# Loading the node features in seven pieces during round 0, with the three-way bf16 split moved to later segments

A Trainium2 kernel in raw Bass, reviewed for correctness before it was run.

## The reference

~~~python
import numpy as np
import jax
import jax.numpy as jnp
def _softmax(x, axis=-1):
    return jax.nn.softmax(x, axis=axis)
def _gelu(x):
    return jax.nn.gelu(x, approximate=True)
def _silu(x):
    return jax.nn.silu(x)
def _sigmoid(x):
    return jax.nn.sigmoid(x)
def _layernorm(x, axis=-1, eps=1e-05):
    m = jnp.mean(x, axis=axis, keepdims=True)
    v = jnp.var(x, axis=axis, keepdims=True)
    return (x - m) / jnp.sqrt(v + eps)
def _scatter_add(tgt, idx, src, axis=0):
    return tgt.at[idx].add(src)
def _segment_sum(src, seg, n):
    return jax.ops.segment_sum(src, seg, n)
kernel_name = 'mk_gnn_resnorm_d1_gnn_r8_9c3e14'
def setup_inputs(seed: int=0):
    np.random.seed(seed)
    _w = jnp.asarray
    def _rec_inputs():
        import jax
        import jax.numpy as jnp
        _gk = jax.random.key(seed)
        x = -0.0008691 + 1 * jax.random.normal(jax.random.fold_in(_gk, 1), (6250, 128), jnp.float32)
        _s = jax.random.randint(jax.random.fold_in(_gk, 2), (100000,), 0, 6250, jnp.int32)
        _d = jax.random.randint(jax.random.fold_in(_gk, 3), (100000,), 0, 6250, jnp.int32)
        _loop = jnp.arange(6250, dtype=jnp.int32)
        src = jnp.concatenate([_s, _d, _loop])
        dst = jnp.concatenate([_d, _s, _loop])
        _o = jnp.argsort(dst, stable=True)
        src = src[_o]
        dst = dst[_o]
        edge_attr_128 = -8.513e-05 + 0.999844 * jax.random.normal(jax.random.fold_in(_gk, 12), (206250, 128), jnp.float32)
        return (x, src, dst, edge_attr_128)
    x, src, dst, edge_attr_128 = _rec_inputs()
    def _L0_gnn_setup():
        import jax, jax.numpy as jnp
        import numpy as np
        N_NODES = 1250
        N_EDGES = 80000
        D = 128
        key = jax.random.key(seed)
        ks = jax.random.split(key, 10)
        sc = 1.0 / np.sqrt(D)
        return {'node_features': jax.random.normal(ks[0], (N_NODES, D), jnp.float32), 'edge_features': jax.random.normal(ks[1], (N_EDGES, D), jnp.float32), 'src': jax.random.randint(ks[2], (N_EDGES,), 0, N_NODES), 'dst': jax.random.randint(ks[3], (N_EDGES,), 0, N_NODES), 'W_node': jax.random.normal(ks[4], (D, D), jnp.float32) * sc, 'b_node': jnp.zeros((D,), jnp.float32), 'W_edge': jax.random.normal(ks[5], (D, D), jnp.float32) * sc, 'b_edge': jnp.zeros((D,), jnp.float32), 'W_msg': jax.random.normal(ks[6], (D, D), jnp.float32) * sc, 'b_msg': jnp.zeros((D,), jnp.float32)}
    _L0_gnn_all = _L0_gnn_setup()
    _L0_gnn_in = {k: v for k, v in _L0_gnn_all.items() if k in ('W_node', 'b_node', 'W_edge', 'b_edge', 'W_msg', 'b_msg')}
    del _L0_gnn_all
    return {'x': x, 'src': src, 'dst': dst, 'edge_attr_128': edge_attr_128, 'L0_gnn_W_node': _L0_gnn_in['W_node'], 'L0_gnn_b_node': _L0_gnn_in['b_node'], 'L0_gnn_W_edge': _L0_gnn_in['W_edge'], 'L0_gnn_b_edge': _L0_gnn_in['b_edge'], 'L0_gnn_W_msg': _L0_gnn_in['W_msg'], 'L0_gnn_b_msg': _L0_gnn_in['b_msg']}
def reference(x, src, dst, edge_attr_128, L0_gnn_W_node, L0_gnn_b_node, L0_gnn_W_edge, L0_gnn_b_edge, L0_gnn_W_msg, L0_gnn_b_msg):
    import jax
    import jax.numpy as jnp
    def _L0_gnn_ref(node_features, edge_features, src, dst, W_node, b_node, W_edge, b_edge, W_msg, b_msg):
        import jax, jax.numpy as jnp
        import numpy as np
        N_NODES = 1250
        N_EDGES = 80000
        D = 128
        h = node_features @ W_node.T + b_node
        e = edge_features @ W_edge.T + b_edge
        msg = h[src] + e
        msg = msg @ W_msg.T + b_msg
        n = node_features.shape[0]
        s = jax.ops.segment_sum(msg, dst, num_segments=n)
        deg = jax.ops.segment_sum(jnp.ones(dst.shape, msg.dtype), dst, num_segments=n)
        return s / jnp.maximum(deg, 1.0)[:, None]
    x = _layernorm(x + _L0_gnn_ref(x, edge_attr_128, src, dst, L0_gnn_W_node, L0_gnn_b_node, L0_gnn_W_edge, L0_gnn_b_edge, L0_gnn_W_msg, L0_gnn_b_msg), axis=-1)
    return x
_drawn_inputs = setup_inputs
def setup_inputs(seed=0):
    import zlib
    import numpy as np
    out = dict(_drawn_inputs(seed))
    spreads = {'L0_gnn_b_node': (0.0, 0.1), 'L0_gnn_b_edge': (0.0, 0.1), 'L0_gnn_b_msg': (0.0, 0.1)}
    factors = {}
    for name, (base, spread) in spreads.items():
        noise = np.random.default_rng([zlib.crc32(name.encode()), seed]).standard_normal(out[name].shape)
        drawn = base * np.exp(spread * noise) if base else spread * noise
        out[name] = jnp.asarray(drawn.astype(out[name].dtype))
    for name, factor in factors.items():
        out[name] = (out[name] * factor).astype(out[name].dtype)
    return out
~~~

## The kernel before

This version passed the check below.

Parts that the change does not touch are left out, as marked.

~~~python
from contextlib import ExitStack
import concourse.bass as bass
from concourse import mybir
ALU = mybir.AluOpType
ACT = mybir.ActivationFunctionType
AX = mybir.AxisListType
F32 = mybir.dt.float32
BF16 = mybir.dt.bfloat16
I32 = mybir.dt.int32
P = 128
D = 128
EPS = 1e-5
CH = 1024
J = CH // P
W = 64
WN = 2
WE = 125
NB = 250
PB = NB // WN
BATCH = 25
SEGS = PB // BATCH
FILL = 5
FILLS = BATCH // FILL
HOT_CUTS = (0, 2, FILLS)
ROW = 550
A_ROUND, B_ROUND = 4, 8
SEG_CHUNKS = [[("A", 0), ("B", 0), ("B", 1)], [("A", 1), ("B", 2), ("B", 3)], [("A", 2), ("B", 4), ("B", 5)],
              [("A", 3), ("B", 6)], [("B", 7)]]
PER_ROUND = A_ROUND + B_ROUND
EDGE_SLOTS = 4
SPLIT_B = (1, 3, 5, 7)
PART_SLOTS = 2
ONEHOT_SLOTS = 3
GATHER_SLOTS = 2
CHUNK_BANKS = 3
M_BANKS = 4
SPAN = 5
ACT_SHARE = 2
SPLIT_BLOCKS = 7
def gnn_layer(nc, x, src, dst, edge_attr, w_node, b_node, w_edge, b_edge, w_msg, b_msg, out):
    N = x.shape[0]
    E = edge_attr.shape[0]
    NFULL = E // CH
    OWN = NFULL * CH
    REPEATED = CH - (E - OWN)
    NCH = NFULL + 1
    GROUPS = N // NB
    SPANS = GROUPS // SPAN
    ROUNDS = (2 * GROUPS + 1) // 3
    G0 = GROUPS - ROUNDS
    CA = A_ROUND * ROUNDS
    LAST_B = NCH - CA - B_ROUND * (ROUNDS - 1)
    PAIRS = (ROUNDS - 3) // 2
    XB = -(-N // P)
    KEYS = WN * XB
    KPAD = -(-KEYS // 4) * 4
    WINDOWS = -(-N // W)
    NP = WINDOWS * W
    NROW = E // ROW
    T1 = NCH - P
    assert N % NB == 0 and NB % WN == 0 and FILL * KEYS <= 512
    assert 1 <= LAST_B <= B_ROUND and G0 == 1 + PAIRS, (ROUNDS, G0, LAST_B)
    assert CA <= P and CA * CH * N >= (G0 * NB + 50) * E
    assert GROUPS % SPAN == 0
    assert E % ROW == 0 and E % WE == 0 and NROW <= 512 and WE <= P
    with ExitStack() as ctx:
        def sb(name, shape, dt=F32):
            return ctx.enter_context(nc.sbuf_tensor(name, shape, dt))
        def psum(name):
            return ctx.enter_context(nc.psum_tensor(name, [P, 512], F32))
        def sem(name):
            return ctx.enter_context(nc.semaphore(name))
        sums = sb("sums", [P, 2, NP])
        x_parts = sb("x_parts", [P, 3, XB, D], BF16)
        COUNTS = XB * NB
        region = sb("region", [P, COUNTS // 2 + max(COUNTS // 2, WN * GROUPS * D, XB * D)])
        degree = sb("degree", [PB, WN * GROUPS])
        captured = sb("captured", [P, 2 + ROUNDS])
        HALF = COUNTS // 2
        slot0, slot1 = region[:, 0:HALF], region[:, HALF:]
        counts = [region[:, k * HALF:(k + 1) * HALF].bitcast(BF16).rearrange("p (b n) -> p b n", b=XB) for k in range(2)]
        place = [0]
        def early(n, dt=F32):
            at = place[0]
            place[0] += n
            assert place[0] <= HALF
            return region[:, at:at + n].bitcast(dt) if dt != F32 else region[:, at:at + n]
        dst_nat = early(2 * CH, I32).rearrange("p (t e) -> p t e", t=2)
        rel_nat = early(CH, BF16).rearrange("p (t e) -> p t e", t=2)
# ... lines 90 to 96 left out
        scratch = early(NROW)
        x_raw = slot1[:, 0:XB * D]
        resid = slot1[0:PB, 0:WN * GROUPS * D].rearrange("p (k d) -> p k d", d=D)
        edges = sb("edges", [P, EDGE_SLOTS, J, D])
# ... lines 101 to 267 left out
        def at_least(eng, s, n):
            if not isinstance(n, int) or n > 0:
                eng.wait_ge(s, n)
        def in_turn(eng, count, step):
            step(0, 0, 0, False)
            step(1, 0, 1, False)
# ... lines 274 to 287 left out
        def chunk_id(m, kind, n):
            return m * A_ROUND + n if kind == "A" else m * B_ROUND + n + CA
        def after(m, last, pos, ahead):
            flat = [c for seg in chunks_of(last) for c in seg]
# ... lines 292 to 294 left out
            if last:
                return None
            kind, n, _ = [c for seg in chunks_of(False) for c in seg][pos + ahead - len(flat)]
            return m + 1, kind, n
        TURN_POS = 9
        assert (TURN_POS + CHUNK_BANKS - 1) % CHUNK_BANKS == CHUNK_BANKS - 1 and PER_ROUND % CHUNK_BANKS == 0
        SPLIT_POS = [pos for seg in chunks_of(False) for kind, n, pos in seg if kind == "B" and n in SPLIT_B]
# ... lines 302 to 308 left out
        A_POS = [pos for seg in chunks_of(False) for kind, n, pos in seg if kind == "A"]
        BLOCK_CUTS = [XB * s // SEGS for s in range(SEGS + 1)]
        def rows_before(half, odd):
            return half * 3 + (4 if odd else 2)
        block = ctx.enter_context(nc.Block())
        @block.sync
        def _(sp):
# ... lines 316 to 330 left out
            for w, a in enumerate((b_node, b_edge)):
                sp.dma_start(bias_col[:, w:w + 1], a.rearrange("(d a) -> d a", a=1)).then_inc(small_in, 16)
            sp.dma_start(bias_m[:, :], b_msg.rearrange("(a d) -> a d", a=1)).then_inc(small_in, 16)
            def load(m, half, odd, last):
                for seg in chunks_of(last):
                    for kind, n, pos in seg:
                        t = m * PER_ROUND + pos
                        k = pos % EDGE_SLOTS
                        at_least(sp, chunk_done, t - EDGE_SLOTS + 1)
                        final = last and kind == "B" and n == LAST_B - 1
                        if isinstance(m, int) and m == 0 and pos == 2:
                            sp.wait_ge(row_counted, 1)
                        if isinstance(m, int) and m == 0 and pos == 3:
                            sp.wait_ge(win_in[0], 32)
                        sp.dma_start(edges[:, k, :, :], edge_last if final else edge_rows[chunk_id(m, kind, n)]).then_inc(edge_in[k], 16)
                        if isinstance(m, int) and m == 0 and pos == 3:
                            sp.dma_start(src_col[:, A_ROUND:CA, :], src[A_ROUND * CH:CA * CH].rearrange("(c p j) -> p c j", p=P, j=J)).then_inc(src_in, 16)
                            sp.wait_ge(x_zeroed, 1)
                            whole = N // P
                            sp.dma_start(x_raw[:, 0:whole * D].rearrange("p (b d) -> p b d", d=D), x[0:whole * P, :].rearrange("(b p) d -> p b d", p=P)).then_inc(x_raw_in, 16)
                            sp.dma_start(x_raw[0:N - whole * P, whole * D:XB * D], x[whole * P:N, :]).then_inc(x_raw_in, 16)
            in_turn(sp, ROUNDS, load)
            sp.wait_ge(x_mm, ROUNDS - 1)
            sp.dma_start(resid.rearrange("p (g h) d -> p g h d", h=WN), x_pairs).then_inc(resid_in, 16)
            sp.wait_ge(flag_ready, 1)
            flag = sp.value_load(flag_int[0:1, 0:1], min_val=0, max_val=1)
            with sp.If(flag > 0):
                sp.wait_ge(resid_biased, SPANS + 1)
                sp.dma_start(resid.rearrange("p (g h) d -> p g h d", h=WN), x_pairs).then_inc(fb_resid_in, 16)
                def fb_load(c, edge_part, dst_part, src_part):
                    sp.wait_ge(fb_chunk_done, c + 1)
                    sp.dma_start(edges[:, 0, :, :], edge_part).then_inc(fb_edge_in, 16)
                    sp.dma_start(fb_dst_int, dst_part.rearrange("a (p j) -> p (a j)", j=J)).then_inc(fb_col_in, 16)
                    sp.dma_start(fb_src_int, src_part.rearrange("a (p j) -> p (a j)", j=J)).then_inc(fb_col_in, 16)
                    sp.dma_start(fb_row_int, dst_part.to_broadcast([PB, CH])).then_inc(fb_row_in, 16)
                with sp.Fori(0, NFULL) as c:
                    fb_load(c, edge_rows[c], dst_chunks[bass.ds(c, 1), :], src_chunks[bass.ds(c, 1), :])
                fb_load(NFULL, edge_last, dst[E - CH:E].rearrange("(a e) -> a e", a=1), src[E - CH:E].rearrange("(a e) -> a e", a=1))
            with sp.Fori(0, SPANS - 1) as s:
# ... lines 370 to 378 left out
        def _(pool):
# ... lines 380 to 386 left out
            def gather(slot, columns, copied, copied_value, done):
# ... lines 388 to 390 left out
                for j in range(J):
                    pool.indirect_dma_start(out=gathered[:, slot, j, :], out_offset=None, in_=x[:, :],
                                            in_offset=bass.IndirectOffsetOnAxis(ap=src_idx[:, slot, j:j + 1], axis=0)).then_inc(done, 16)
            def gather_chunk(m, n):
                slot = n % GATHER_SLOTS
                if n >= GATHER_SLOTS:
                    at_least(pool, chunk_done, m * PER_ROUND + A_POS[n - GATHER_SLOTS] + 1)
                else:
                    at_least(pool, chunk_done, (m - 1) * PER_ROUND + A_POS[A_ROUND + n - GATHER_SLOTS] + 1)
                pass_waits()
                gather(slot, src_col[:, bass.ds(m * A_ROUND + n, 1), :].rearrange("p a j -> p (a j)"), idx_copied,
                       m * A_ROUND + n + 1, x_in[slot])
            def search_row(job, group):
# ... lines 404 to 407 left out
                pass_waits()
                pool.indirect_dma_start(out=rows[:, :], out_offset=None, in_=dst.rearrange("(r e) -> r e", e=ROW),
                                        in_offset=bass.IndirectOffsetOnAxis(ap=row_idx[:, 0:1], axis=1)).then_inc(row_in, 16)
            def load_windows(kind, number, arrays):
                pool.wait_ge(start_ready[kind], number + 1)
                pass_waits()
                for to, array in arrays:
                    pool.indirect_dma_start(out=to[:, :], out_offset=None, in_=array.rearrange("(r e) -> r e", e=WE),
                                            in_offset=bass.IndirectOffsetOnAxis(ap=start_int[kind][:, 0:1], axis=1)).then_inc(win_in[kind], 16)
            def step(m, half, odd, last):
                job = rows_before(half, odd)
                for s in range(SEGS):
# ... lines 420 to 468 left out
        def _(pe):
# ... lines 470 to 490 left out
            def chunk(m, kind, n, pos, last):
# ... lines 492 to 500 left out
                if is_split(kind, n):
# ... lines 502 to 504 left out
                    parts = (halves(edges[:, k, :, :])[1], upper, lower)
                    for p, part in enumerate(parts):
                        for j in range(J):
                            mm = pe.matmul(chunk_ps[pos % CHUNK_BANKS][:, W:2 * W], part[:, j, :], onehot_bf(pos % ONEHOT_SLOTS)[:, j, :],
                                           start=(p == 0 and j == 0), stop=(p == len(parts) - 1 and j == J - 1))
                    mm.then_inc(chunk_done, 1)
# ... lines 511 to 518 left out
            def turn_keys(m):
                pe.wait_ge(keys_ready, m + 1)
                if not (isinstance(m, int) and m == 0):
                    pe.wait_ge(chunk_added, (m - 1) * PER_ROUND + TURN_POS)
                turned = turn_ps[:, :].bitcast(BF16)
                pe.transpose(turned[0:WE, 0:PB], row_bf[:, :], ident_bf[0:PB, 0:PB])
                pe.transpose(turned[0:WE, P:P + PB], key_bf[:, :], ident_bf[0:PB, 0:PB]).then_inc(keys_turned, 1)
            def count_batch(m, s):
                for f in range(FILLS):
# ... lines 528 to 531 left out
                    if fill >= M_BANKS:
                        pe.wait_ge(bank_moved, m * (SEGS * FILLS) + (fill - M_BANKS + 1))
                    else:
                        before = max(q for q in range(SEGS * FILLS) if q % M_BANKS == bank)
                        at_least(pe, bank_moved, (m - 1) * (SEGS * FILLS) + (before + 1))
# ... lines 537 to 541 left out
            def apply_x(g, odd, s):
                if s == 0:
                    pe.wait_ge(bank_moved, (g + 1) * (SEGS * FILLS))
                    at_least(pe, x_added, g)
                for b in range(BLOCK_CUTS[s], BLOCK_CUTS[s + 1]):
                    for part in range(3):
                        mm = pe.matmul(x_ps[:, 0:NB], x_parts[:, part, b, :], counts[odd][:, b, :],
                                       start=(b == 0 and part == 0), stop=(b == XB - 1 and part == 2))
                if s == SEGS - 1:
                    mm.then_inc(x_mm, 1)
            def step(m, half, odd, last):
                first = isinstance(m, int) and m == 0
                for s, seg in enumerate(chunks_of(last)):
                    for kind, n, pos in seg:
                        chunk(m, kind, n, pos, last)
                        if first and pos == 1:
                            turn_keys(0)
                        if pos == TURN_POS and not last:
                            turn_keys(m + 1)
                    count_batch(m, s)
                    if isinstance(m, int) and m == 1 and s == 0:
                        pe.wait_ge(x_lo, XB // SPLIT_BLOCKS)
                    if not first:
                        apply_x(m - 1, 1 - odd, s)
            in_turn(pe, ROUNDS, step)
            pe.wait_ge(caps_ready, 1)
            sums_of = chunk_ps[0]
            pe.wait_ge(chunk_added, NCH)
            pe.matmul(sums_of[0:1, 0:2], ones[:, 0:1], captured[:, 0:2], start=True, stop=True)
            pe.matmul(sums_of[0:1, 2:3], ones[0:CA, 0:1], captured[0:CA, 0:1], start=True, stop=True)
            pe.matmul(sums_of[0:1, 3:3 + ROUNDS], ones[0:PB, 0:1], captured[0:PB, 2:2 + ROUNDS], start=True, stop=True)
            pe.matmul(sums_of[0:1, 64:64 + WN * GROUPS], ones[0:PB, 0:1], degree[:, :], start=True, stop=True).then_inc(caps_summed, 1)
            for s in range(SEGS):
                apply_x(ROUNDS - 1, 0, s)
            pe.wait_ge(flag_ready, 1)
            flag = pe.value_load(flag_int[0:1, 0:1], min_val=0, max_val=1)
            with pe.If(flag > 0):
                with pe.Fori(0, NCH) as c:
                    with pe.Fori(0, WINDOWS) as w:
                        pe.wait_ge(fb_edge_in, (c + 1) * 16)
# ... lines 582 to 584 left out
            def apply_weights(g, i):
                if i != 1:
                    pe.wait_ge(applied_moved, g + 1 if i == 0 else g)
                for k in range(2):
                    mm = pe.matmul(count_ps[i % 2][:, 0:NB], w_both[:, k, :], sums[:, k, bass.ds(g * NB, NB)], start=(k == 0), stop=(k == 1))
                mm.then_inc(applied_mm, 1)
            def turn_applied(g, i):
                pe.wait_ge(applied_moved, g + 2)
                if i != 1:
                    pe.wait_ge(resid_ready, (g + 1 if i == 0 else g) * WN)
                for h in range(WN):
                    mm = pe.transpose(count_ps[2 + i % 2][0:PB, h * D:(h + 1) * D], applied[i % 2][:, h:NB:WN], ident[:, :])
# ... lines 597 to 605 left out
        def _(dve):
# ... lines 607 to 612 left out
            dve.memset(captured[:, :], 0.0)
            link(dve.memset(x_raw[:, (XB - 1) * D:XB * D], 0.0))
            dve.sem_inc(x_zeroed, 1)
            dve.wait_ge(consts, 5)
            dve.tensor_scalar(node_half[:, :], window_node[:, :], -0.5, None, ALU.add).then_inc(half_ready, 1)
            dve.tensor_scalar(ident[:, :], iota_we[:, :], iota_p[:, 0:1], None, ALU.is_equal).then_inc(ident_ready, 1)
            dve.tensor_scalar(ident_bf[:, :], iota_we[:, :], iota_p[:, 0:1], None, ALU.is_equal).then_inc(ident_ready, 1)
            dve.wait_ge(firsts_in, 48)
            dve.tensor_copy(scratch[0:1, :], firsts_int[:, :]).then_inc(firsts_ready, 1)
            link(dve.tensor_scalar(base_int[:, :], chunk_firsts, float(NP - W), 0.0, ALU.min, ALU.max))
            dve.wait_ge(dst_in, 96)
            dve.tensor_scalar(is_last[:, :], iota_p[:, :], float(T1 - 1), 1.0e5, ALU.is_equal, ALU.mult)
# ... lines 625 to 658 left out
            def find_start(job, kind, group):
                dve.wait_ge(row_counted, job + 1)
                dve.scalar_tensor_tensor(start_tmp[:, :], sign_sum[:, :], 0.5, row_middle[:, bass.ds(group, 1)], ALU.mult, ALU.add).then_inc(start_step, 1)
                dve.wait_ge(start_step, job * 2 + 1)
                dve.tensor_scalar(start[kind][:, :], start_tmp[:, :], float(E - WE), 0.0, ALU.min, ALU.max).then_inc(start_step, 1)
                dve.wait_ge(start_step, job * 2 + 2)
                dve.tensor_copy(start_int[kind][:, :], start[kind][:, :]).then_inc(start_ready[kind], 1)
# ... lines 666 to 669 left out
            def make_keys(m, jobs):
                group = m + G0
                dve.wait_ge(win_in[0], (m + 1) * 32)
                at_least(dve, keys_turned, m)
                dve.tensor_scalar(src_block[:, :], win_src[:, :], 7, None, ALU.logical_shift_right).then_inc(key_step, 1)
                dve.tensor_scalar(src_row[:, :], win_src[:, :], P - 1, None, ALU.bitwise_and).then_inc(key_step, 1)
                at_least(dve, degree_step, jobs * WN)
                dve.tensor_scalar(rel_key[:, :], win_dst[0][:, :], window_node[:, bass.ds(group, 1)], float(XB), ALU.subtract, ALU.mult).then_inc(key_step, 1)
                dve.tensor_scalar(early_edge[:, :], iota_we[0:PB, 0:WE], start[0][:, 0:1], float(CA * CH), ALU.add, ALU.is_lt).then_inc(key_step, 1)
                dve.wait_ge(key_step, m * 6 + 4)
# ... lines 680 to 683 left out
            def count_keys(m, jobs):
                count_degree(0, m + G0, XB)
                dve.wait_ge(degree_step, jobs * WN + WN)
                dve.wait_ge(keys_ready, m + 1)
                dve.tensor_scalar(held[:, WN, :], key_bf[:, :], 0.0, None, ALU.is_ge).then_inc(keys_used, 1)
                dve.wait_ge(keys_used, m * 2 + 1)
                dve.scalar_tensor_tensor(held[:, WN, :], key_bf[:, :], float(KEYS), held[:, WN, :], ALU.is_lt, ALU.mult,
                                         accum_out=captured[0:PB, bass.ds(m + 2, 1)]).then_inc(keys_used, 1)
                dve.wait_ge(keys_used, m * 2 + 2)
            def only_degrees(k, jobs):
                dve.wait_ge(win_in[1], (k + 1) * 16)
                at_least(dve, degree_step, jobs * WN)
                dve.tensor_scalar(rel_key[:, :], win_dst[1][:, :], window_node[:, bass.ds(k, 1)], None, ALU.subtract).then_inc(only_step, 1)
                dve.wait_ge(only_step, k + 1)
                count_degree(1, k, 1)
            def degrees_before(half, odd):
                return half * 3 + (3 if odd else 1)
            def make_hots(m, odd, s):
                if s == 0:
# ... lines 703 to 713 left out
            def make_onehot(m, kind, n, pos):
                t = m * PER_ROUND + pos
                at_least(dve, chunk_done, t - ONEHOT_SLOTS + 1)
                rel = rel_col[:, bass.ds(chunk_id(m, kind, n), 1), :]
                to = onehot_bf(pos % ONEHOT_SLOTS) if is_split(kind, n) else onehot[:, pos % ONEHOT_SLOTS, :, :]
                dve.tensor_tensor(to, iota_bf[:, 0:W].rearrange("p (a w) -> p a w", a=1).to_broadcast([P, J, W]),
                                  rel.rearrange("p a j -> p j a").to_broadcast([P, J, W]), ALU.is_equal).then_inc(onehot_ready, 1)
            def split_edges(m, n, pos):
                index = SPLIT_B.index(n)
                part_slot, k = index % PART_SLOTS, pos % EDGE_SLOTS
                if index >= PART_SLOTS:
                    before = m * PER_ROUND + SPLIT_POS[index - PART_SLOTS] + 1
                else:
                    before = (m - 1) * PER_ROUND + SPLIT_POS[max(i for i in range(len(SPLIT_B)) if i % PART_SLOTS == part_slot)] + 1
                at_least(dve, chunk_done, before)
# ... lines 729 to 733 left out
                dve.tensor_tensor(lower, rest, upper, ALU.subtract).then_inc(split_ready, 1)
            def add_chunk(m, kind, n, pos, groups_added):
                t = m * PER_ROUND + pos
                at = dve.value_load(base_int[0:1, bass.ds(chunk_id(m, kind, n), 1)], min_val=0, max_val=NP - W)
                at_least(dve, chunk_added, t)
                if kind == "A":
                    at_least(dve, x_added, groups_added)
                dve.wait_ge(chunk_done, t + 1)
                k0, kn = (0, 2) if kind == "A" else (1, 1)
                to = sums[:, k0:2, bass.ds(at, W)]
                dve.tensor_tensor(to, to, chunk_ps[pos % CHUNK_BANKS][:, k0 * W:2 * W].rearrange("p (k w) -> p k w", k=kn), ALU.add).then_inc(chunk_added, 1)
            def add_group(g, chunks):
                at_least(dve, chunk_added, chunks)
                dve.wait_ge(x_mm, g + 1)
                to = sums[:, 0, bass.ds((g + G0) * NB, NB)]
                dve.tensor_tensor(to, to, x_ps[:, 0:NB], ALU.add).then_inc(x_added, 1)
            def split_rest(to, part, seen, signal):
                wide = SPLIT_BLOCKS * D
                for k in range(XB // SPLIT_BLOCKS):
                    dve.wait_ge(seen, k + 1)
                    dve.tensor_tensor(to(k), x_raw[:, k * wide:(k + 1) * wide],
                                      x_parts[:, part, k * SPLIT_BLOCKS:(k + 1) * SPLIT_BLOCKS, :].rearrange("p b d -> p (b d)"),
                                      ALU.subtract).then_inc(signal, 1)
            def step(m, half, odd, last):
                first = isinstance(m, int) and m == 0
                second = isinstance(m, int) and m == 1
                groups_added = m - 1 if not (first or second) else 0
                for s, seg in enumerate(chunks_of(last)):
                    for kind, n, pos in seg:
                        if pos == 1 and not first and not second:
                            add_group(m - 2, m * PER_ROUND)
                        if pos > 0:
                            back = [c for sg in chunks_of(last) for c in sg][pos - 1]
                            add_chunk(m, back[0], back[1], back[2], groups_added)
                        elif not first:
                            back = [c for sg in chunks_of(False) for c in sg][-1]
                            add_chunk(m - 1, back[0], back[1], back[2], groups_added)
                        ahead = after(m, last, pos, ONEHOT_SLOTS - 1)
                        if ahead is not None:
                            am, akind, an = ahead
                            flat = pos + ONEHOT_SLOTS - 1
                            over = flat >= PER_ROUND and not last
                            make_onehot(am, akind, an, flat - PER_ROUND if over else flat)
                            if is_split(akind, an):
                                split_edges(am, an, flat)
                    if s < SEGS - 1:
                        make_hots(m, odd, s + 1)
                    elif not last:
                        make_hots(m + 1, 1 - odd, 0)
                    if s == 0 and odd:
                        only_degrees(half, degrees_before(half, 1) - 1)
                    if s == 1 and not last:
                        make_keys(m + 1, degrees_before(half, odd))
                    if s == 4 and not last:
                        count_keys(m + 1, degrees_before(half, odd))
                    if s == 2 and not odd and not last:
                        find_start(rows_before(half, 0), 1, half)
                    if s == 3 and not last:
                        find_start(rows_before(half, odd) + (0 if odd else 1), 0, m + (G0 + 2))
                    if first and s == 1:
                        split_rest(lambda k: x_raw[:, k * SPLIT_BLOCKS * D:(k + 1) * SPLIT_BLOCKS * D], 0, x_hi, x_rest)
                    if first and s == 3:
                        split_rest(lambda k: x_parts[:, 2, k * SPLIT_BLOCKS:(k + 1) * SPLIT_BLOCKS, :].rearrange("p b d -> p (b d)"), 1, x_mid, x_lo)
            make_onehot(0, "A", 0, 0)
            make_onehot(0, "B", 0, 1)
            link(dve.memset(sums[:, 1, :], 0.0))
            find_start(0, 0, G0)
            count_captured()
            make_keys(0, 0)
            count_keys(0, 0)
            find_start(1, 0, G0 + 1)
            dve.wait_ge(rows_before_ready, GROUPS + 1)
            row_starts(0, G0)
            row_starts(G0 + 2, GROUPS + 1)
            make_hots(0, 0, 0)
            dve.wait_ge(sums_zeroed, 1)
            in_turn(dve, ROUNDS, step)
            flat = [c for sg in chunks_of(True) for c in sg]
            add_chunk(ROUNDS - 1, *flat[-1], ROUNDS - 2)
            dve.wait_ge(degree_step, GROUPS * WN)
# ... lines 814 to 818 left out
            link(dve.tensor_reduce(totals[:, 2:3], chunk_ps[0][0:1, 64:64 + WN * GROUPS], AX.X, ALU.add))
            link(dve.tensor_scalar(totals[:, 0:3], totals[:, 0:3], float(E), None, ALU.not_equal))
            link(dve.tensor_reduce(totals[:, 3:4], totals[:, 0:3], AX.X, ALU.max))
            dve.tensor_copy(flag_int[:, :], totals[:, 3:4]).then_inc(flag_ready, 1)
            dve.tensor_scalar(has_edge[:, :], degree[:, :], 1.0, None, ALU.min).then_inc(has_edge_ready, 1)
            add_group(ROUNDS - 2, NCH)
            dve.wait_ge(x_added, ROUNDS - 1)
# ... lines 826 to 829 left out
            with dve.If(flag > 0):
# ... lines 831 to 835 left out
                def fb_chunk(c, last):
                    dve.wait_ge(fb_col_in, (c + 1) * 32)
                    dve.tensor_copy(fb_rel, fb_dst_int).then_inc(fb_moved, 1)
                    if last:
                        dve.wait_ge(fb_moved, c * (WINDOWS + 1) + 1)
                        dve.tensor_scalar(fb_pos, iota_p[:, 0:1].to_broadcast([P, J]), float(J), None, ALU.mult).then_inc(fb_chain, 1)
                        dve.wait_ge(fb_chain, 3)
                        dve.tensor_tensor(fb_pos, fb_pos, iota_we[:, 0:J], ALU.add).then_inc(fb_chain, 1)
# ... lines 844 to 848 left out
                    with dve.Fori(0, WINDOWS) as w:
# ... lines 850 to 853 left out
                        dve.wait_ge(fb_onehot, n + 1)
                        dve.tensor_scalar(fb_rel, fb_rel, -float(W), None, ALU.add).then_inc(fb_moved, 1)
                        dve.wait_ge(fb_mm, n + 1)
                        to = sums[:, :, bass.ds(w * W, W)]
# ... lines 858 to 871 left out
                for h in range(WN):
                    dve.tensor_scalar(fb_node.rearrange("p (g h) -> p g h", h=WN)[:, :, h], window_node[:, 0:GROUPS], float(h), None, ALU.add).then_inc(fb_chain2, 1)
                dve.wait_ge(fb_chain2, WN)
                with dve.Fori(0, NFULL) as c:
                    fb_chunk(c, False)
                fb_chunk(NFULL, True)
                dve.tensor_scalar(has_edge[:, :], degree[:, :], 1.0, None, ALU.min).then_inc(fb_has_edge_ready, 1)
                dve.wait_ge(fb_resid_biased, SPANS + 1)
            dve.sem_inc(applied_moved, 1)
            dve.sem_inc(applied_turned, 1)
            dve.sem_inc(resid_ready, WN)
            dve.sem_inc(sums_ready, 1)
            link(dve.tensor_scalar(recip[:, :], degree[:, :], 1.0, None, ALU.max))
            link(dve.reciprocal(recip[:, :], recip[:, :]))
            def add_message(g, i):
# ... lines 887 to 899 left out
            def make_variance(s):
# ... lines 901 to 906 left out
                dve.wait_ge(var_step, s * 7 + 3)
                dve.tensor_scalar(gap, gap, 0.5, None, ALU.mult).then_inc(var_step, 1)
                dve.tensor_scalar(var, var, 1.0 / D, EPS, ALU.mult, ALU.add).then_inc(var_step, 1)
                dve.tensor_scalar(mu, mu, 0.5, None, ALU.mult).then_inc(var_step, 1)
                dve.wait_ge(var_step, s * 7 + 6)
                dve.tensor_tensor(gap, gap, gap, ALU.mult).then_inc(var_step, 1)
                dve.wait_ge(var_step, s * 7 + 7)
                dve.tensor_tensor(var, var, gap, ALU.add).then_inc(var_ready, 1)
            def make_scale(s):
# ... lines 916 to 918 left out
                dve.scalar_tensor_tensor(columns(shift, s), columns(mean, s), -1.0, columns(rstd, s), ALU.mult, ALU.mult).then_inc(shift_ready, 1)
            def span_stats(s, first):
                dve.wait_ge(resid_biased, s + 2)
                for i in range(SPAN):
                    add_message(s * SPAN + i, i)
                    if i == 2 and not first:
                        make_scale(s - 1)
                    if i > 0:
                        take_stats(s * SPAN + (i - 1))
                take_stats(s * SPAN + (SPAN - 1))
                make_variance(s)
            span_stats(0, True)
            with dve.Fori(0, SPANS - 1) as s:
                span_stats(s + 1, False)
            make_scale(SPANS - 1)
            for i in range(ACT_SHARE, SPAN * WN):
                k = (SPANS - 1) * SPAN * WN + i
                dve.tensor_scalar(resid[:, k, :], resid[:, k, :], mean[:, k:k + 1], rstd[:, k:k + 1], ALU.subtract, ALU.mult).then_inc(dve_y_ready, 1)
        @block.scalar
        def _(act):
            def round_part(part, seen, signal):
                wide = SPLIT_BLOCKS * D
                for k in range(XB // SPLIT_BLOCKS):
                    if seen is not None:
                        act.wait_ge(seen, k + 1)
                    act.copy(x_parts[:, part, k * SPLIT_BLOCKS:(k + 1) * SPLIT_BLOCKS, :].rearrange("p b d -> p (b d)"),
                             x_raw[:, k * wide:(k + 1) * wide]).then_inc(signal, 1)
            def count_row(job, group):
                act.wait_ge(row_in, (job + 1) * 16)
                at_least(act, start_step, job * 2)
                act.activation(row_signs[:, :], rows[:, :], ACT.Sign, bias=node_half[:, bass.ds(group, 1)], scale=-1.0,
                               accum_out=sign_sum[:, :]).then_inc(row_counted, 1)
            def spread_keys(m, odd):
                act.wait_ge(keys_turned, m + 1)
                turned = turn_ps[:, :].bitcast(BF16)
                at_least(act, bank_filled, (m - 1) * (SEGS * FILLS))
                for four, at in ((row4, 0), (key4, P)):
                    ins = act.copy(four[0:WE, odd, :, :], turned[0:WE, at:at + PB].rearrange("p (w a) -> p w a", a=1).to_broadcast([WE, PB, 4]))
                ins.then_inc(keys_spread, 1)
            def move_bank(m, odd, fill):
                act.wait_ge(bank_filled, m * (SEGS * FILLS) + (fill + 1))
                act.copy(counts[odd][:, :, fill * FILL * WN:(fill + 1) * FILL * WN],
                         count_ps[fill % M_BANKS][:, 0:FILL * KEYS].rearrange("p (n b) -> p b n", b=XB)).then_inc(bank_moved, 1)
            def step(m, half, odd, last):
                first = isinstance(m, int) and m == 0
                for s in range(SEGS):
                    if s == 0:
                        at_least(act, x_mm, m - 1)
                    if s == 1 and first:
                        act.wait_ge(x_raw_in, 32)
                        round_part(0, None, x_hi)
                    if s == 2 and first:
                        round_part(1, x_rest, x_mid)
                    if s == 0 and isinstance(m, int) and m == 1:
                        act.wait_ge(x_lo, XB // SPLIT_BLOCKS)
                    if s == 2 and not odd and not last:
                        count_row(rows_before(half, 0), half)
                    if s == 3 and not last:
                        spread_keys(m + 1, 1 - odd)
                        count_row(rows_before(half, odd) + (0 if odd else 1), m + (G0 + 2))
                    for f in range(FILLS):
                        move_bank(m, odd, s * FILLS + f)
            def count_samples(groups, before):
                for k, g in enumerate(groups):
                    at_least(act, rows_before_ready, before + k)
                    act.activation(row_signs[:, 0:NROW], firsts[0:PB, :], ACT.Sign, bias=node_half[:, g:g + 1], scale=-1.0,
                                   accum_out=row_count[:, g:g + 1]).then_inc(rows_before_ready, 1)
            act.wait_ge(firsts_spread, 1)
            act.copy(firsts, count_ps[2][:, 0:NROW]).then_inc(firsts_copied, 1)
            act.wait_ge(firsts_copied, 1)
            act.wait_ge(half_ready, 1)
            others = [g for g in range(GROUPS + 1) if g not in (G0, G0 + 1)]
            count_samples((G0, G0 + 1), 0)
            count_samples(others[:len(others) // 2], 2)
# ... lines 993 to 1000 left out
            act.wait_ge(prologue_done, 1)
            in_turn(act, ROUNDS, step)
            def move_applied(s, i):
                g = s * SPAN + i
                act.wait_ge(applied_mm, g + 1)
                if i != 1:
                    act.wait_ge(applied_turned, g + 1 if i == 0 else g)
                act.copy(applied[i % 2], count_ps[i % 2][:, 0:NB]).then_inc(applied_moved, 1)
            def take_roots(s):
# ... lines 1010 to 1018 left out
            for s in range(SPANS + 1):
                for i in range(SPAN):
                    if s < SPANS:
                        move_applied(s, i)
                    if s > 0 and i == 1:
                        take_roots(s - 1)
                    behind = s - 1 if i > 2 else s - 2
                    if 0 <= behind < SPANS - 1:
                        normalize(behind, *((i - 3) * WN, (i - 2) * WN) if i > 2 else ((i + 2) * WN, (i + 3) * WN))
            normalize(SPANS - 1, 0, ACT_SHARE)
_INS = ["x", "src", "dst", "edge_attr_128", "L0_gnn_W_node", "L0_gnn_b_node", "L0_gnn_W_edge", "L0_gnn_b_edge",
        "L0_gnn_W_msg", "L0_gnn_b_msg"]
def kernel(**inputs):
# ... lines 1032 to 1037 left out
    for name in _INS:
        a = _np.ascontiguousarray(inputs[name])
        arrays[f"in_{name}_dram"] = a
        args.append(nc.dram_tensor(f"in_{name}_dram", a.shape, _mybir.dt.from_np(a.dtype), kind="ExternalInput").ap())
    out = nc.dram_tensor("out_dram", inputs["x"].shape, _mybir.dt.float32, kind="ExternalOutput").ap()
# ... lines 1043 to 1046 left out
~~~

## The change

The single large load of `x` into `x_raw` is cut into `PIECES` block groups, one issued behind each edge load at positions 3 to 9 of round 0, so that it no longer delays the edge stream. The scalar engine rounds each piece to bf16 as soon as that piece has arrived instead of waiting for all of `x`. The high, middle and low split steps move to segments 3 and 4 of round 0, which still finishes them before round 1 needs `x_parts` and the memory under `x_raw`.

~~~diff
--- before.py
+++ after.py
@@ -51,8 +51,9 @@
     CA = A_ROUND * ROUNDS
     LAST_B = NCH - CA - B_ROUND * (ROUNDS - 1)
     PAIRS = (ROUNDS - 3) // 2
     XB = -(-N // P)
+    PIECES = XB // SPLIT_BLOCKS
     KEYS = WN * XB
     KPAD = -(-KEYS // 4) * 4
     WINDOWS = -(-N // W)
     NP = WINDOWS * W
@@ -345,11 +346,15 @@
                         sp.dma_start(edges[:, k, :, :], edge_last if final else edge_rows[chunk_id(m, kind, n)]).then_inc(edge_in[k], 16)
                         if isinstance(m, int) and m == 0 and pos == 3:
                             sp.dma_start(src_col[:, A_ROUND:CA, :], src[A_ROUND * CH:CA * CH].rearrange("(c p j) -> p c j", p=P, j=J)).then_inc(src_in, 16)
                             sp.wait_ge(x_zeroed, 1)
-                            whole = N // P
-                            sp.dma_start(x_raw[:, 0:whole * D].rearrange("p (b d) -> p b d", d=D), x[0:whole * P, :].rearrange("(b p) d -> p b d", p=P)).then_inc(x_raw_in, 16)
-                            sp.dma_start(x_raw[0:N - whole * P, whole * D:XB * D], x[whole * P:N, :]).then_inc(x_raw_in, 16)
+                        piece = pos - 3
+                        if isinstance(m, int) and m == 0 and 0 <= piece < PIECES:
+                            b0, b1 = piece * SPLIT_BLOCKS, min((piece + 1) * SPLIT_BLOCKS, N // P)
+                            sp.dma_start(x_raw[:, b0 * D:b1 * D].rearrange("p (b d) -> p b d", d=D),
+                                         x[b0 * P:b1 * P, :].rearrange("(b p) d -> p b d", p=P)).then_inc(x_raw_in, 16)
+                            if piece == PIECES - 1:
+                                sp.dma_start(x_raw[0:N - b1 * P, b1 * D:XB * D], x[b1 * P:N, :]).then_inc(x_raw_in, 16)
             in_turn(sp, ROUNDS, load)
             sp.wait_ge(x_mm, ROUNDS - 1)
             sp.dma_start(resid.rearrange("p (g h) d -> p g h d", h=WN), x_pairs).then_inc(resid_in, 16)
             sp.wait_ge(flag_ready, 1)
@@ -559,9 +564,9 @@
                         if pos == TURN_POS and not last:
                             turn_keys(m + 1)
                     count_batch(m, s)
                     if isinstance(m, int) and m == 1 and s == 0:
-                        pe.wait_ge(x_lo, XB // SPLIT_BLOCKS)
+                        pe.wait_ge(x_lo, PIECES)
                     if not first:
                         apply_x(m - 1, 1 - odd, s)
             in_turn(pe, ROUNDS, step)
             pe.wait_ge(caps_ready, 1)
@@ -748,9 +753,9 @@
                 to = sums[:, 0, bass.ds((g + G0) * NB, NB)]
                 dve.tensor_tensor(to, to, x_ps[:, 0:NB], ALU.add).then_inc(x_added, 1)
             def split_rest(to, part, seen, signal):
                 wide = SPLIT_BLOCKS * D
-                for k in range(XB // SPLIT_BLOCKS):
+                for k in range(PIECES):
                     dve.wait_ge(seen, k + 1)
                     dve.tensor_tensor(to(k), x_raw[:, k * wide:(k + 1) * wide],
                                       x_parts[:, part, k * SPLIT_BLOCKS:(k + 1) * SPLIT_BLOCKS, :].rearrange("p b d -> p (b d)"),
                                       ALU.subtract).then_inc(signal, 1)
@@ -789,11 +794,11 @@
                     if s == 2 and not odd and not last:
                         find_start(rows_before(half, 0), 1, half)
                     if s == 3 and not last:
                         find_start(rows_before(half, odd) + (0 if odd else 1), 0, m + (G0 + 2))
-                    if first and s == 1:
+                    if first and s == 3:
                         split_rest(lambda k: x_raw[:, k * SPLIT_BLOCKS * D:(k + 1) * SPLIT_BLOCKS * D], 0, x_hi, x_rest)
-                    if first and s == 3:
+                    if first and s == 4:
                         split_rest(lambda k: x_parts[:, 2, k * SPLIT_BLOCKS:(k + 1) * SPLIT_BLOCKS, :].rearrange("p b d -> p (b d)"), 1, x_mid, x_lo)
             make_onehot(0, "A", 0, 0)
             make_onehot(0, "B", 0, 1)
             link(dve.memset(sums[:, 1, :], 0.0))
@@ -935,13 +940,12 @@
                 k = (SPANS - 1) * SPAN * WN + i
                 dve.tensor_scalar(resid[:, k, :], resid[:, k, :], mean[:, k:k + 1], rstd[:, k:k + 1], ALU.subtract, ALU.mult).then_inc(dve_y_ready, 1)
         @block.scalar
         def _(act):
-            def round_part(part, seen, signal):
+            def round_part(part, seen, step, signal):
                 wide = SPLIT_BLOCKS * D
-                for k in range(XB // SPLIT_BLOCKS):
-                    if seen is not None:
-                        act.wait_ge(seen, k + 1)
+                for k in range(PIECES):
+                    act.wait_ge(seen, (k + 1) * step + (step if part == 0 and k == PIECES - 1 else 0))
                     act.copy(x_parts[:, part, k * SPLIT_BLOCKS:(k + 1) * SPLIT_BLOCKS, :].rearrange("p b d -> p (b d)"),
                              x_raw[:, k * wide:(k + 1) * wide]).then_inc(signal, 1)
             def count_row(job, group):
                 act.wait_ge(row_in, (job + 1) * 16)
@@ -963,15 +967,14 @@
                 first = isinstance(m, int) and m == 0
                 for s in range(SEGS):
                     if s == 0:
                         at_least(act, x_mm, m - 1)
-                    if s == 1 and first:
-                        act.wait_ge(x_raw_in, 32)
-                        round_part(0, None, x_hi)
-                    if s == 2 and first:
-                        round_part(1, x_rest, x_mid)
+                    if s == 3 and first:
+                        round_part(0, x_raw_in, 16, x_hi)
+                    if s == 4 and first:
+                        round_part(1, x_rest, 1, x_mid)
                     if s == 0 and isinstance(m, int) and m == 1:
-                        act.wait_ge(x_lo, XB // SPLIT_BLOCKS)
+                        act.wait_ge(x_lo, PIECES)
                     if s == 2 and not odd and not last:
                         count_row(rows_before(half, 0), half)
                     if s == 3 and not last:
                         spread_keys(m + 1, 1 - odd)
~~~

## The check

The check is the build for the chip, then a run in the instruction-level simulator with its race detector on. The run must end, and the outputs must be finite and agree with the reference within bounds. The ways it can end:

A. it passes
B. a data race: two accesses to the same memory (SBUF, PSUM or DRAM) that nothing orders, a PSUM bank conflict among them
C. a semaphore race: a wait that different increments can meet, or an increment or clear that is not ordered with a wait and can change what the wait sees
D. deadlock or hang: instructions wait on each other for ever, whether the build finds the cycle, the simulator stops, or the run times out
E. NaN or inf turns up in an output or on the way
F. wrong values: finite, but they differ from the reference by more than the check allows
G. a read of memory that was never written or still holds another tile's data, or an access out of bounds
H. the build refuses the kernel: no space, an operand or instruction that the hardware rules do not allow, or a check of the builder such as low-precision accumulation
I. the chip stops the program with an error

## The review, before the run

**Sizes.** N = 6250 gives XB = 49, and `PIECES` = 49 // 7 = 7. ROUNDS = 17, CA = 68 and LAST_B = 6. A round has 12 positions, so `piece = pos - 3` covers 0..6 at positions 3..9.

**Shapes and bounds: safe.** Pieces 0 to 5 cover seven blocks each. Piece 6 has b0 = 42 and b1 = min(49, 48) = 48, so it covers six blocks. The tail DMA then loads 6250 - 6144 = 106 rows into block 48. Rows 106..127 of that block are zeroed by the memset behind `x_zeroed`, which sp still awaits at position 3, before any piece. No byte of `x_raw` is read unwritten.

**Total counts: safe.** `x_raw_in` receives 7·16 + 16 = 128. The last wait in `round_part(0, ...)` is 7·16 + 16 = 128. `x_hi`, `x_rest`, `x_mid` and `x_lo` each get seven increments, and the waits run to k + 1 = 7 or to `PIECES`.

**Deadlock: none found.**
- sp issues piece 6 once `chunk_done` reaches 6, which needs nothing from the split.
- Scalar segment 3 waits only for `x_raw_in`, then runs `spread_keys` and `count_row`.
- DVE segment 3 runs `find_start`, which needs that `count_row`, and then `split_rest` to `x_rest`.
- Scalar segment 4 waits for `x_rest`, which DVE posts before its own segment 4.
- DVE then posts `x_lo`, and both the scalar engine and PE wait for it in round 1.
- If `make_hots` waits for PE fills, those need scalar bank moves that come after waits already satisfied.

**Reuse of slot1: safe.** `counts[1]` shares bytes with `x_raw`. Its first write is in round 1, after `act.wait_ge(x_lo, PIECES)`. The last DVE read of `x_raw` precedes the seventh `x_lo`. `resid` is loaded only after `x_mm` reaches 16.

**x_parts: safe.** PE reads all three parts after `pe.wait_ge(x_lo, PIECES)`. The scalar writes reach PE through `x_hi` and `x_mid`, then DVE, then `x_lo`.

**Numerics: unchanged.** The same copies and subtractions run on the same blocks.

**The doubtful place: `x_raw_in`.** The old code waited once, for 32, the total of both DMAs. The new code waits at each intermediate step: `act.wait_ge(seen, (k + 1) * step + ...)`, that is 16, 32, ..., 96, then 128. Eight DMAs add to this one semaphore.

Nothing makes piece p + 1 wait for piece p to land. The guard before each load is `at_least(sp, chunk_done, t - EDGE_SLOTS + 1)`. That speaks of edge chunks. Sharing the sync queue does not by itself make one piece land before the next. The Trainium skill's page "DMA: Bandwidth & Descriptors" says completion is not FIFO per issuing engine, and that two in-flight DMAs sharing a semaphore can satisfy a wait meant for the first.

With numbers, and by the count alone, a wait for 16 can be met by eight engine increments of piece 0 and eight of piece 1. The tail makes it worse. By the same page's rule for engine counts, 106 rows use k = 2 engines, so the sequencer posts 14 increments at once. The wait for 96 can pass on 80 + 14 + 2 with piece 5 mostly missing.

Arriving late in segment 3 makes the pieces likely to have landed, but the lateness alone supplies no ordering. PE's bank fills prove that the edges arrived, not that all of `x` did. Elsewhere the visible code avoids the pattern: `edge_in[k]` and `x_in[slot]` are per slot, and `firsts_in` and `dst_in` are awaited with a single value each.

A detector that asks which increments can meet a wait should report `x_raw_in` at its first intermediate wait. Its safety would rest on the simulator treating one HWDGE queue as completing in order. This line deserves the least trust. One semaphore per piece, or a single wait for 128, would close it.

**Chances:** A 24%, B 7%, C 60%, D 4%, E 1%, F 1%, G 1%, H 1%, I 1%.

Forecast: C

## The result

The version failed with a semaphore race.

~~~text
SemaphoreRace: Activation (I-7694) waits for semaphore $104 x_raw_in >= 96, which can be met by SP (I-91) (incremented it to 96) and also by SP (I-95) (incremented it to 128): on hardware the wait may pass after either.
~~~

## The repair

A later version passed the same check. Against the failing version:

~~~diff
--- before.py
+++ after.py
@@ -935,22 +935,23 @@
             span_stats(0, True)
             with dve.Fori(0, SPANS - 1) as s:
                 span_stats(s + 1, False)
             make_scale(SPANS - 1)
             for i in range(ACT_SHARE, SPAN * WN):
                 k = (SPANS - 1) * SPAN * WN + i
                 dve.tensor_scalar(resid[:, k, :], resid[:, k, :], mean[:, k:k + 1], rstd[:, k:k + 1], ALU.subtract, ALU.mult).then_inc(dve_y_ready, 1)
         @block.scalar
         def _(act):
-            def round_part(part, seen, step, signal):
+            def round_part(part, seen, signal):
                 wide = SPLIT_BLOCKS * D
                 for k in range(PIECES):
-                    act.wait_ge(seen, (k + 1) * step + (step if part == 0 and k == PIECES - 1 else 0))
+                    if seen is not None:
+                        act.wait_ge(seen, k + 1)
                     act.copy(x_parts[:, part, k * SPLIT_BLOCKS:(k + 1) * SPLIT_BLOCKS, :].rearrange("p b d -> p (b d)"),
                              x_raw[:, k * wide:(k + 1) * wide]).then_inc(signal, 1)
             def count_row(job, group):
                 act.wait_ge(row_in, (job + 1) * 16)
                 at_least(act, start_step, job * 2)
                 act.activation(row_signs[:, :], rows[:, :], ACT.Sign, bias=node_half[:, bass.ds(group, 1)], scale=-1.0,
                                accum_out=sign_sum[:, :]).then_inc(row_counted, 1)
             def spread_keys(m, odd):
                 act.wait_ge(keys_turned, m + 1)
@@ -963,21 +964,22 @@
                 act.wait_ge(bank_filled, m * (SEGS * FILLS) + (fill + 1))
                 act.copy(counts[odd][:, :, fill * FILL * WN:(fill + 1) * FILL * WN],
                          count_ps[fill % M_BANKS][:, 0:FILL * KEYS].rearrange("p (n b) -> p b n", b=XB)).then_inc(bank_moved, 1)
             def step(m, half, odd, last):
                 first = isinstance(m, int) and m == 0
                 for s in range(SEGS):
                     if s == 0:
                         at_least(act, x_mm, m - 1)
                     if s == 3 and first:
-                        round_part(0, x_raw_in, 16, x_hi)
+                        act.wait_ge(x_raw_in, (PIECES + 1) * 16)
+                        round_part(0, None, x_hi)
                     if s == 4 and first:
-                        round_part(1, x_rest, 1, x_mid)
+                        round_part(1, x_rest, x_mid)
                     if s == 0 and isinstance(m, int) and m == 1:
                         act.wait_ge(x_lo, PIECES)
                     if s == 2 and not odd and not last:
                         count_row(rows_before(half, 0), half)
                     if s == 3 and not last:
                         spread_keys(m + 1, 1 - odd)
                         count_row(rows_before(half, odd) + (0 if odd else 1), m + (G0 + 2))
                     for f in range(FILLS):
                         move_bank(m, odd, s * FILLS + f)
~~~

## Why

**The fault.** Eight DMAs add 16 each to one semaphore, `x_raw_in`: pieces 0 to 6 and the tail with the last 106 rows. The failing version waits on the running total inside `round_part`:

`act.wait_ge(seen, (k + 1) * step + (step if part == 0 and k == PIECES - 1 else 0))`

With `step` = 16 and `PIECES` = 7 the waits are 16, 32, 48, 64, 80, 96 and then 128. Each of the first six is meant to say that piece k has landed. A partial count, while later pieces may be in flight that nothing orders after that wait or after the increments it counts, does not by itself say which DMA supplied it.

**How the message arises.** The wait for 96 is the one at k = 5, so it stands for piece 5 at position 8. In issue order piece 5 is the sixth increment, the one that brings the total to 96: I-91 in the message.

After piece 5, sp runs position 9 in code order: the `chunk_done` wait, the edge load, piece 6 and the tail. If every wait and every `dma_start` takes one number, these are I-92, I-93, I-94 and I-95. I-95 is then the tail, which fits "incremented it to 128", the eighth multiple of 16.

Nothing orders the tail's increment with this wait. The guard at position 9 is `chunk_done` at 6, which concerns edge chunks 0 to 5. PE and sp can get there without the scalar engine having passed its wait for 96. Pieces 0 to 4 give 80, and the tail's 16 makes 96 without piece 5. That is the second way of meeting the wait that the tool names.

**The repair.** Two lines in `step` remove the fault:

`act.wait_ge(x_raw_in, (PIECES + 1) * 16)`
`round_part(0, None, x_hi)`

The wait is now for 128, the sum of all eight DMAs, so it can be met only when every one has given its full 16. No order among them matters. This is a cure, not a silencing of the check: no copy reads `x_raw` before all of `x` is in. The price is that the scalar engine no longer starts on a piece as it arrives.

The `if seen is not None:` guard in `round_part` is what lets part 0 run without waits of its own. Dropping `step` leaves part 1 as it was: its `x_rest` waits were 1 to 7 and still are, since DVE posts them one at a time in its own order.

The rest of the earlier change stays in the passing version: seven loads behind seven edge loads, `PIECES`, and the move to segments 3 and 4. Those lines were not at fault.

**Not settled.** By the count argument the waits for 16 to 80 look open as well, yet the message names 96. The evidence does not show how the checker treats several DMAs of one queue, or why it stopped at this wait. A separate semaphore per piece, which would keep the overlap, was not run.

## On a chip

It could do harm on a chip: the Trainium skill's page "DMA: Bandwidth & Descriptors" says that DMAs of one issuing engine need not complete in order, and reports stale reads measured on trn2 when in-flight DMAs shared one semaphore. The scalar copy, or the subtraction after it, could then read a piece that has not landed, or a late piece could overwrite the remainder that DVE stores back into `x_raw`. The late start in segment 3 gives the pieces time to land but does not order piece 5, piece 6 or the tail, and no chip run is shown.

## The review in hindsight

The review forecast the right case. The deciding step was to compare the waits with the total: "The new code waits at each intermediate step: `act.wait_ge(seen, (k + 1) * step + ...)`, that is 16, 32, ..., 96, then 128. Eight DMAs add to this one semaphore." It then refused to let `chunk_done` or the shared queue stand in for an order.

Its worked case, "The wait for 96 can pass on 80 + 14 + 2 with piece 5 mostly missing", is the wait that the tool named, with the tail as the likely second increment. It also named the cure that the repair used, a single wait for 128.

One prediction missed. It said that the detector "should report `x_raw_in` at its first intermediate wait", which is 16; the report is for 96. The review had already said that the tail makes the wait for 96 worse; its expectation for 16 rested on two neighbouring full-width pieces, and the message does not show how the checker treats those.

## What to carry to other kernels

When one load is cut into pieces, look at what its semaphore wait becomes. Where nothing else increments the semaphore, a wait for the sum of all its DMAs does not depend on their completion order; a wait for a partial sum, while later pieces may be in flight that nothing orders after that wait or after the increments it counts, does not by itself say which piece has landed, even when one queue issued them all. Give each piece in flight its own semaphore, or wait once for the total. Look hardest at an odd-shaped tail DMA, since it may run on fewer engines and its increments can come ahead of an earlier piece's.
